# A change to a kernel

A Trainium2 kernel in raw Bass. Each change is traced through the code before it is run; then its result is given, and at the end why.

## The inputs

From the reference program:

~~~python
kernel_name = 'mk_conv_attn_hybrid_d4_conv_nhwc96_r4_de6c17'
~~~

The reference program's inputs, by name, type and shape:

~~~text
x: float32 [32, 56, 56, 24]
L0_conv_ln1_g: float32 [24]
L0_conv_ln1_b: float32 [24]
L0_conv_wq: float32 [24, 24]
L0_conv_wk: float32 [24, 24]
L0_conv_wv: float32 [24, 24]
L0_conv_wo: float32 [24, 24]
L0_conv_bo: float32 [24]
L0_conv_w1: float32 [24, 96]
L0_conv_b1: float32 [96]
L0_conv_w2: float32 [96, 24]
L0_conv_b2: float32 [24]
L0_conv_ln2_g: float32 [24]
L0_conv_ln2_b: float32 [24]
L1_conv_ln_w: float32 [24]
L1_conv_ln_b: float32 [24]
L1_conv_w_in: float32 [24, 96]
L1_conv_b_in: float32 [96]
L1_conv_conv_w: float32 [3, 3, 48, 24]
L1_conv_conv_b: float32 [24]
L2_attn_w1: float32 [48, 24]
L2_attn_bn1_gamma: float32 [48]
L2_attn_bn1_beta: float32 [48]
L2_attn_bn1_mean: float32 [48]
L2_attn_bn1_var: float32 [48]
L2_attn_r: float32 [48, 48]
L2_attn_i: float32 [48, 48]
L2_attn_rb: float32 [48]
L2_attn_ib: float32 [48]
L2_attn_w2: float32 [24, 48]
L2_attn_bn2_gamma: float32 [24]
L2_attn_bn2_beta: float32 [24]
L2_attn_bn2_mean: float32 [24]
L2_attn_bn2_var: float32 [24]
L2_ffn_W1: float32 [96, 24]
L2_ffn_b1: float32 [96]
L2_ffn_W2: float32 [24, 96]
L2_ffn_b2: float32 [24]
L3_attn_w1: float32 [48, 24]
L3_attn_bn1_gamma: float32 [48]
L3_attn_bn1_beta: float32 [48]
L3_attn_bn1_mean: float32 [48]
L3_attn_bn1_var: float32 [48]
L3_attn_r: float32 [48, 48]
L3_attn_i: float32 [48, 48]
L3_attn_rb: float32 [48]
L3_attn_ib: float32 [48]
L3_attn_w2: float32 [24, 48]
L3_attn_bn2_gamma: float32 [24]
L3_attn_bn2_beta: float32 [24]
L3_attn_bn2_mean: float32 [24]
L3_attn_bn2_var: float32 [24]
L3_ffn_W1: float32 [96, 24]
L3_ffn_b1: float32 [96]
L3_ffn_W2: float32 [24, 96]
L3_ffn_b2: float32 [24]
~~~

## The kernel

This version passes the check below. Parts that the changes do not touch are left out, as marked.

~~~python
import numpy as np
from contextlib import ExitStack
import concourse.bass as bass
from concourse import mybir
from concourse.alu_op_type import AluOpType as ALU
F32 = mybir.dt.float32
F16 = mybir.dt.float16
F8 = mybir.dt.float8e5
ACT = mybir.ActivationFunctionType
AX = mybir.AxisListType
B, HW, C = 32, 56, 24
NTOK = HW * HW
QI = 4
NQ = B // QI
RW = 32
WS, SHIFT, NH, DH = 7, 3, 3, 8
L = WS * WS
NW = HW // WS
# ... lines 19 to 21 left out
CI = 48
TR = 8
TT = TR * HW
NT = HW // TR
# ... lines 26 to 37 left out
PADW = HW + 2
KEEP = [("center", 128), ("variance", 128), ("hmask", 3), ("wo", 128),
# ... lines 40 to 49 left out
    at, out = 0, {}
# ... lines 51 to 54 left out
KEEP_AT, KEEP_N = offsets(KEEP)
RAW_AT, RAW_N = offsets(RAW)
RAW_LOADED = RAW_AT["w2"][0]
LN_WIN1, LN_WIN2, LN_CONV, LN_FIRST = 0, 1, 2, 7
def LN_MIX(l):
# ... lines 60 to 80 stand in the diff
                order.append((LN_FFN(l), s))
            if l == 0 and 0 <= s - 2 < NT:
                order.append((LN_MIX(1), s - 2))
            if l == 1 and s < NW:
                order.append((LN_WIN1, s))
    return order
LN_ORDER = _tile_order()
LN_N = len(LN_ORDER)
LN_AT = {t: k for k, t in enumerate(LN_ORDER)}
LN_AT.update({(LN_FIRST, i): i - NW for i in range(NW)})
def ln_count(q, k):
# ... lines 92 to 97 stand in the diff
    which, i = LN_ORDER[k] if k >= 0 else (LN_FIRST, k + NW)
    if which == LN_FIRST:
# ... lines 100 to 125 stand in the diff
def query_bank(u):
    return 6 if u else 5
def key_bank(u):
    return 7 if u else 4
# ... lines 130 to 166 left out
def build_kernel(nc, x, keep, raw, g2, g4, out, nq=NQ):
    ctx = ExitStack()
    with ctx:
        def sb(name, shape, dt=F32):
            return ctx.enter_context(nc.sbuf_tensor(name, shape, dt))
        def sem(name):
            return ctx.enter_context(nc.semaphore(name))
        keep_sb = sb("keep_sb", [128, KEEP_N])
        g2_sb = sb("g2_sb", [120, HALF, 3 * HW])
        turns = sb("turns", [121, 2, 2 * HW])
        terms = sb("terms", [121, 2, 2, CI])
        piece = sb("piece", [121, 2, CHUNK, 2 * HW])
        f1_all = nc.dram_tensor("f1_all", (2, 121, CI * 2 * HW), F32, kind="Internal").ap()
        spike = sb("spike", [128, 1])
        g4_sb = sb("g4_sb", [122, HW, 2, HW])
        clip = sb("clip", [112, 2])
# ... lines 183 to 191 stand in the diff
        ident = sb("ident", [128, 128])
        spread = sb("spread", [128, 128])
        w1 = sb("w1", [128, HID])
        w2 = sb("w2", [HID, RW])
        wconv = sb("wconv", [128, 9, RW])
        mix1 = sb("mix1", [128, 2, QI * CI])
        mix2 = sb("mix2", [YR, 2, 2 * RW])
        ffn1 = sb("ffn1", [128, 2, HC, 128], F8)
        ffn2 = sb("ffn2", [128, 2, HC, 128], F8)
        fb8 = sb("fb8", [128, 2 * (HC + 1)], F8)
        fb = sb("fb", [128, 2 * (HC + 1)])
        bn_bias = sb("bn_bias", [128, 2])
        area_hz = sb("area_hz", [128, 2 * NTOK + 64 * PAIR])
        area_ty = sb("area_ty", [128, HW * PAIR + NTOK + HW * 64])
# ... lines 206 to 208 left out
        ps = ctx.enter_context(nc.psum_tensor("ps", [128, 8, 512], F32))
        def K(name):
            at, n = KEEP_AT[name]
            return keep_sb[:, at:at + n]
# ... lines 213 to 215 left out
        xhc = xh[:, :].rearrange("p (w h) -> p w h", h=64)
# ... lines 217 to 224 left out
        at = 0
        km, at = part(area_h, at, 2, NW, NH * L)
        qk, at = part(area_h, NTOK, 5, NW, PADL)
        qs, ks = qk[:, 0:2], qk[:, 2:5]
        mx, at = part(area_h, at, 2, 2 * NW * NH)
        mxt, at = part(area_h, at, 2, SIDE)
        assert at <= 2 * NTOK
        qm, at = part(area_t, 0, 3, NW, NH * L)
        pt, at = part(area_t, at, 2, 2, 6 * L)
        assert at <= HW * PAIR
        osb, at = part(area_y, 0, 2, TW)
        osn, at = part(area_y, at, 2, TW)
        lns, at = part(area_y, at, TW)
        rec, at = part(area_y, at, TW)
        assert at <= NTOK
# ... lines 240 to 245 left out
        pad = area_t[:, 0:PADW * PADW].rearrange("p (h w) -> p h w", w=PADW)
        yc, at = [None, None], 0
        for g in range(GROUPS):
            yc[g], at = part(area_y, at, QI, CW[g])
        assert at <= NTOK
# ... lines 251 to 259 left out
        m29, at = part(area_t, 0, QI * CI)
        down, at = part(area_t, at, 2, 2 * RW)
        yy = area_h[:, 0:2 * NTOK].rearrange("p (g n) -> p g n", g=2)
        xq8 = area_t[:, 0:NTOK // 4].bitcast(F8)
        at = NTOK // 4
        a16 = area_t[:, at:at + HC * TT].bitcast(F16).rearrange("p (b m n) -> p b m n", b=2, m=HC)
        at += HC * TT
        r16 = area_t[:, at:at + HC * TT // 2].bitcast(F16).rearrange("p (m n) -> p m n", m=HC)
        at += HC * TT // 2
        hq8 = area_t[:, at:at + HC * TT // 2].bitcast(F8).rearrange("p (b m n) -> p b m n", b=2, m=HC)
        at += HC * TT // 2
        o16 = area_t[:, at:at + TT].bitcast(F16).rearrange("p (b n) -> p b n", b=2)
        at += TT
        p16 = area_t[:, at:at + TT // 2].bitcast(F16)
        assert at + TT // 2 <= HW * PAIR
# ... lines 275 to 277 left out
        su_pe, su_ve, su_sc = sem("setup_product"), sem("setup_vector"), sem("setup_root")
        centered, squared, var_made, logged, root, normed = (
            sem("centered"), sem("squared"), sem("variance_made"), sem("variance_logged"),
# ... lines 281 to 294 left out
        border, conved, neg_exped, log1ped, sigmoided, silued, conv_moved, conv_added = (
            sem("border_zeroed"), sem("conv_made"), sem("conv_negative_exp"), sem("conv_log"),
            sem("conv_sigmoid"), sem("silu_done"), sem("silu_at_its_image"), sem("conv_added"))
# ... lines 298 to 304 left out
            sem("mixer_kept_by_vector"))
        f_up, f_half, f_relu, f_hid, f_down, f_out, f_bias, ffn_added = (
            sem("ffn_up"), sem("ffn_up_half"), sem("ffn_relu"), sem("ffn_hidden"), sem("ffn_down"),
            sem("ffn_down_half"), sem("ffn_biased"), sem("ffn_added"))
# ... lines 309 to 314 stand in the diff
            sp.dma_start(area_h[:, 0:RAW_LOADED], raw[:, 0:RAW_LOADED]).then_inc(loaded, 16)
            sp.sem_inc(stored, 1)
            def load(q):
                sp.dma_start(xw[:, :], x[bass.ds(q, 1), :, :].rearrange("a p n -> (a p) n")
                             ).then_inc(x_loaded, 16)
            def store(q):
                for a, b in ((0, NT - 1), (NT - 1, NT)):
                    sp.wait_ge(ffn_added, q * 2 * NT + NT + b)
                    for j in range(QI):
                        sp.dma_start(out[bass.ds(q, 1), C * j:C * j + C, TT * a:TT * b].rearrange("a p n -> (a p) n"),
                                     xs[RW * j:RW * j + C, TT * a:TT * b]).then_inc(stored, 16)
# ... lines 326 to 394 left out
        def _(gp):
# ... lines 396 to 399 left out
            def ones_in_ring():
                gp.sem_inc(passed_gp, 1)
                for jj in range(2):
                    r = slice(64 * jj, 64 * jj + L)
# ... lines 404 to 407 left out
            gp.wait_ge(su_ve, N_SETUP_VE)
# ... lines 409 to 432 left out
            gp.tensor_scalar(back, back, -1.0, None, ALU.mult).then_inc(signs_made, 1)
            gp.wait_ge(signs_made, 3)
            whole = [121, CHUNK, 2 * HW]
            for n in range(2 * CI // CHUNK):
# ... lines 437 to 439 left out
                for u in range(2):
                    gp.tensor_tensor(
                        piece[:, u, :, :], terms[:, l, u, c0:c0 + CHUNK].unsqueeze(2).broadcast_to(whole),
                        turns[:, u, :].unsqueeze(1).broadcast_to(whole), ALU.mult).then_inc(table_made, 1)
# ... lines 444 to 449 left out
            def input_pads():
                gp.memset(xhc[:, 1:HW, HW:64], 0.0)
                gp.memset(xhc[:, 0, HW + 1:64], 0.0)
                gp.tensor_copy(xhc[:, 0, HW:HW + 1], spike[:, :]).then_inc(extra, 1)
            for q in range(nq):
                gp.wait_ge(attended, q * NW + NW)
                gp.sem_inc(passed_gp, 1)
                gp.memset(pad[:, 0:1, :], 0.0)
                gp.memset(pad[:, HW + 1:HW + 2, :], 0.0)
                gp.memset(pad[:, 1:HW + 1, 0:1], 0.0)
                gp.memset(pad[:, 1:HW + 1, HW + 1:HW + 2], 0.0).then_inc(border, 1)
                gp.wait_ge(stored, 1 + q * 32 * QI)
                xv = xw[:, :].rearrange("p (i w a b) -> p i a w b", w=NW, a=WS, b=WS)
                ov = xs[:, :].rearrange("p (h w) -> p h w", w=HW)
                for n_row, i in enumerate(MLP_ORDER):
                    gp.wait_ge(mlp_added, q * NW + n_row + 1)
                    gp.sem_inc(passed_gp, 1)
                    top = WS - SHIFT
                    rows = ((0, WS, WS * i + SHIFT),) if i < NW - 1 else (
                        (0, top, HW - top), (top, WS, 0))
                    cols = ((0, NW - 1, 0, WS, SHIFT), (NW - 1, NW, 0, top, HW - top),
                            (NW - 1, NW, top, WS, 0))
                    for a0, a1, h in rows:
# ... lines 473 to 492 left out
        def mixer_move(stage, j, n):
            bank = bank_of(n)
            if stage == ST_H:
                at = h1[0:121, 0:1, 4 * j:4 * j + 1]
                dst = bass.AP(at.tensor, at.offset, [*at.ap[0:1], [64, 2], [120, CI], [1, 4]])
                return dst, ps[0:121, bank, 0:4 * PAIR].rearrange("p (w a s) -> p a s w", a=2, s=CI)
            if stage == ST_F1:
                return (tt[0:120, :, :, 8 * j:8 * j + 8].rearrange("p r k (s g) -> p (r k) s g", g=2),
                        ps[0:120, bank:bank + 2, 0:TT].rearrange("p g (s n) -> p n s g", n=2 * HW))
            if stage == ST_F2:
                return (zz[j % 2][0:112, :, 0:HALF:HALF - 1].rearrange("p s k -> p k s"),
                        ps[0:112, bank, 0:2 * PAIR].rearrange("p (k s) -> p k s", k=2))
            if stage == ST_I1:
                c = 8 * (j // 2)
                return (vv[0:122, :, CI * (j % 2) + c:CI * (j % 2) + c + 8],
                        ps[0:122, bank, 0:TT].rearrange("p (s n) -> p n s", n=HW))
            return (yy[0:YR, :, :].rearrange("p g (h w) -> p (g h) w", w=HW)[:, :, 4 * j:4 * j + 4],
                    ps[0:YR, bank, 0:TT].rearrange("p (w h) -> p h w", h=2 * HW))
# ... lines 511 to 516 left out
        def _(act):
            act.wait_ge(su_ve, 1)
            act.activation(R("var"), R("var"), ACT.Sqrt).then_inc(su_sc, 1)
            def square(q, which, i):
                k = LN_AT[which, i]
                w = ln_width(which)
# ... lines 523 to 536 stand in the diff
                act.activation(rs[:, k % 2, 0:w], lv[:, k % 2, 0:w], ACT.Exp, scale=-0.5
                               ).then_inc(root, 1)
            def norm(q, which):
                for i in range(NW + 1):
                    if i < NW:
                        square(q, which, i)
                    if i >= 1:
                        invert(q, which, i - 1)
            def window_attention(q):
                for n in range(-8, STEPS + 4):
# ... lines 547 to 573 left out
                    if dw == 1 and 0 <= t - 1 < NW:
                        act.wait_ge(sum_spread, q * NW + t)
                        act.activation(lns, ps[:, 5, 0:TW], ACT.Ln).then_inc(sum_logged, 1)
# ... lines 577 to 579 left out
                        act.activation(rec, lns, ACT.Exp, scale=-1.0).then_inc(sum_inverted, 1)
                    if dw == 1 and 0 <= t + 1 < NW:
# ... lines 582 to 585 left out
                        act.activation(mxt[0:2 * NW * NH, u % 2, :], ps[0:2 * NW * NH, 6, 0:SIDE], ACT.Copy,
                                       scale=-1.0).then_inc(max_kept, 1)
                    if dw == 2 and 0 <= t - 2 < NW:
                        square(q, LN_WIN2, t - 2)
                    if dw == 3 and 0 <= t - 2 < NW:
                        invert(q, LN_WIN2, t - 2)
                square(q, LN_WIN2, NW - 1)
                invert(q, LN_WIN2, NW - 1)
# ... lines 594 to 597 left out
                        act.wait_ge(down_made, q * NW + u // 2 - 1)
                    b = 2 * (u % 3)
                    act.activation(hid[0:HID, u % 4, :, :], ps[0:HID, b:b + 2, 0:TW], ACT.Gelu
                                   ).then_inc(geglu, 1)
# ... lines 602 to 609 stand in the diff
                    k = (q * GROUPS + g) * 2
                    act.wait_ge(conved, q * GROUPS + g + 1)
                    for p in range(2):
                        act.activation(yc[g][:, 2 * p:2 * p + 2, :],
                                       ps[:, 4 * g + 2 * p:4 * g + 2 * p + 2, 0:CW[g]], ACT.Exp, scale=-1.0,
                                       bias=act_bias[:, 0:1]).then_inc(neg_exped, 1)
                    for p in range(2):
                        o = yc[g][:, 2 * p:2 * p + 2, :]
                        act.wait_ge(neg_exped, k + p + 1)
                        act.activation(o, o, ACT.Ln, bias=act_bias[:, 1:2]).then_inc(log1ped, 1)
                    for p in range(2):
                        o = yc[g][:, 2 * p:2 * p + 2, :]
# ... lines 622 to 629 stand in the diff
                for st in range(ST_FFN):
                    for j in range(ST_STEPS[st]):
                        n = step_of(l, st, j)
                        if on_scalar(n):
                            act.wait_ge(filled, q * FILLS + n + 1)
# ... lines 635 to 637 left out
            def ffn(q, l):
                for s in range(FFN_SLOTS):
                    if 0 <= s - 1 < NT:
                        invert(q, LN_FFN(l), s - 1)
                    if l == 0 and 0 <= s - 3 < NT:
                        invert(q, LN_MIX(1), s - 3)
                    if l == 1 and 0 <= s - 1 < NW:
                        invert(q, LN_WIN1, s - 1)
                    if 0 <= s - 2 < NT:
# ... lines 647 to 650 left out
                        act.activation(o16[:, s % 2, :], ps[:, 7, 0:TT], ACT.Copy
                                       ).then_inc(f_out, 1)
                    if 0 <= s - 1 < NT:
                        k = l * NT + s - 1
                        for m in range(HC):
# ... lines 656 to 658 left out
                            act.activation(a16[:, (s - 1) % 2, m, :], ps[:, 4 + m, 0:TT], ACT.Copy
# ... lines 660 to 662 left out
                    if l == 0 and 0 <= s - 2 < NT:
                        square(q, LN_MIX(1), s - 2)
# ... lines 665 to 676 left out
        def _(ve):
            n_su, n_half = [0], [0]
            def su(ins):
                n_su[0] += 1
                ins.then_inc(su_ve, 1)
                ve.wait_ge(su_ve, n_su[0])
            ve.wait_ge(loaded, 32)
            su(ve.tensor_scalar(R("var"), R("var"), EPS, None, ALU.add))
            ve.wait_ge(su_sc, 1)
            su(ve.reciprocal(R("var"), R("var")))
            su(ve.tensor_tensor(R("gamma"), R("gamma"), R("var"), ALU.mult))
            su(ve.tensor_tensor(R("mean"), R("mean"), R("gamma"), ALU.mult))
            su(ve.tensor_tensor(R("beta"), R("beta"), R("mean"), ALU.subtract))
            ve.wait_ge(down_loaded, 48)
            for l in range(2):
                a, b = l * QI * CI, (l + 1) * QI * CI
                su(ve.tensor_tensor(R("mean")[:, a:b], R("m28"), R("beta")[:, a:b], ALU.mult))
                su(ve.tensor_tensor(R("var")[:, a:b], R(f"mix1_{l}"), R("gamma")[:, a:b], ALU.mult))
                su(ve.tensor_tensor(mix1[:, l, :], R("var")[:, a:b], R("mean")[:, a:b], ALU.add))
                a = 2 * QI * CI + l * 2 * RW
                su(ve.tensor_tensor(mix2[:, l, :], down[0:YR, l, :],
                                    R("gamma")[0:YR, a:a + 2 * RW], ALU.mult))
                su(ve.tensor_copy(ffn1[:, l, :, :].rearrange("p m n -> p (m n)"), R(f"ffn1_{l}"),
                                  saturate=False))
                su(ve.tensor_copy(ffn2[:, l, :, :].rearrange("p m n -> p (m n)"), R(f"ffn2_{l}"),
                                  saturate=False))
            ve.wait_ge(m29_loaded, 32)
            for l in range(2):
                su(ve.scalar_tensor_tensor(mix1[:, l, :], m29, float(HW), mix1[:, l, :], ALU.mult, ALU.add))
            su(ve.tensor_reduce(spike[:, :], m29.rearrange("p (j n) -> p n j", j=QI)[:, 0:1, :], AX.X, ALU.add))
            su(ve.tensor_copy(bn_bias[:, :], R("beta")[:, NBN - 2:NBN]))
            su(ve.tensor_scalar(act_bias[:, 0:1], K("cb"), -1.0, None, ALU.mult))
            su(ve.tensor_scalar(act_bias[:, 1:2], K("cb"), 0.0, 1.0, ALU.mult, ALU.add))
            su(ve.tensor_copy(fb8[:, :], R("fb"), saturate=False))
            su(ve.tensor_copy(fb[:, :], fb8[:, :]))
            ve.wait_ge(su_pe, 5)
            su(ve.tensor_scalar(wq[:, :], ps[:, 0, 0:128], float(DH) ** -0.5, None, ALU.mult))
            su(ve.tensor_copy(wk[:, :], ps[:, 0, 128:256]))
            wk28 = wk[:, :].rearrange("p (j n) -> p j n", n=RW)[:, :, 28:29]
            su(ve.tensor_tensor(wk28, wk28, R("m28").rearrange("p (j n) -> p j n", n=CI)[:, :, 0:1], ALU.add))
            wv_of = ps[:, 0, 256:256 + 3 * QI * 2 * VW].rearrange("p (t g jj u n) -> p t u jj g n",
                                                          t=3, g=2, jj=2, u=2)
            for h, (ti, u) in enumerate(((0, 0), (0, 1), (1, 0))):
                su(ve.tensor_copy(wv[:, :, :].rearrange("p jj (g h d) -> p h jj g d", g=2, h=NH)[:, h],
                                  wv_of[:, ti, u, :, :, 0:DH]))
            su(ve.tensor_reduce(w1[:, :].rearrange("p (m n) -> p m n", m=HC),
                                ps[:, 1, 0:HC * 128].rearrange("p (m j n) -> p m n j", m=HC, j=QI),
                                AX.X, ALU.add))
            su(ve.tensor_copy(R("d1")[0:CI, :].rearrange("p (j n) -> p j n", n=RW),
                              ps[0:CI, 1, HC * 128:HC * 128 + RW].unsqueeze(1).broadcast_to([CI, QI, RW])))
            n_win = n_su[0]
            assert n_win == N_WIN, n_win
            ve.wait_ge(su_pe, 6)
            su(ve.tensor_copy(wconv[:, :, :], ps[:, 0, 0:9 * RW].rearrange("p (t n) -> p t n", t=9)))
            assert n_su[0] == N_SETUP_VE, n_su[0]
            def scale(q, which, i, o, **kw):
                k = LN_AT[which, i]
                w = ln_width(which)
                ve.wait_ge(root, ln_count(q, k))
                a, b = ps[:, center_bank(k), 0:w], rs[:, k % 2, 0:w]
                if len(o.shape) == 3:
                    a, b = (v.rearrange("p (h w) -> p h w", w=o.shape[2]) for v in (a, b))
# ... lines 739 to 746 stand in the diff
                scale(q, LN_MIX(l), i,
                      xhc[:, :, TR * i:TR * i + TR].rearrange("p w h -> p h w"))
            def window_attention(q):
                for n in range(-8, STEPS + 5):
# ... lines 751 to 762 left out
                    if dw == 0 and 0 <= t - 2 < NW:
                        sl = slice(TW * (t - 2), TW * (t - 1))
                        ve.wait_ge(projected, q * NW + t - 1)
                        ve.scalar_tensor_tensor(xw[:, sl], ps[:, 5, 0:TW], K("bo"), xw[:, sl],
                                                ALU.add, ALU.add).then_inc(attended, 1)
                    if dw == 0 and 0 <= t - 3 < NW:
                        scale_windows(q, LN_WIN2, t - 3)
                    if dw == 1 and t + 2 < NW:
# ... lines 771 to 774 left out
                        ve.tensor_tensor(
                            km[:, u % 2, :, :].rearrange("p w (h n) -> p w h n", n=L),
                            ks[:, u % 3, :, 0:L].unsqueeze(2).broadcast_to([128, NW, NH, L]),
                            K("hmask").unsqueeze(1).unsqueeze(3).broadcast_to([128, NW, NH, L]),
                            ALU.mult).then_inc(k_masked, 1)
# ... lines 780 to 792 left out
                    if dw == 3 and t + 2 < NW:
# ... lines 794 to 797 left out
                        ve.tensor_tensor(
                            qm[:, u % 3, :, :].rearrange("p w (h n) -> p w h n", n=L),
                            qs[:, u % 2, :, 0:L].unsqueeze(2).broadcast_to([128, NW, NH, L]),
                            K("hmask").unsqueeze(1).unsqueeze(3).broadcast_to([128, NW, NH, L]),
                            ALU.mult).then_inc(q_masked, 1)
                    if dw == 2 and 0 <= t - 1 < NW:
# ... lines 804 to 806 left out
                        ve.tensor_tensor(osn[:, (t - 1) % 2, :], osb[:, (t - 1) % 2, :], rec, ALU.mult
                                         ).then_inc(out_normed, 1)
            def mlp(q):
                for i in range(NW):
                    ve.wait_ge(down_made, q * NW + i + 1)
                    row = MLP_ORDER[i]
                    sl = slice(TW * row, TW * row + TW)
# ... lines 814 to 820 stand in the diff
                        k = (q * GROUPS + g) * 2 + p
                        o = yc[g][:, 2 * p:2 * p + 2, :]
                        ve.wait_ge(sigmoided, k + 1)
                        ve.scalar_tensor_tensor(o, ps[:, 4 * g + 2 * p:4 * g + 2 * p + 2, 0:CW[g]], K("cb"), o,
                                                ALU.add, ALU.mult).then_inc(silued, 1)
                    for c in range(CHUNKS):
                        sl = chunk_rows(g, c)
# ... lines 828 to 837 stand in the diff
                        n = step_of(l, st, j)
                        if not on_scalar(n):
                            ve.wait_ge(filled, q * FILLS + n + 1)
                            if st == ST_F2:
# ... lines 842 to 855 left out
            def ffn(q, l):
                o = l * (HC + 1)
                for s in range(FFN_SLOTS):
                    if s < NT:
                        n = step_of(l, ST_FFN, s)
                        ve.wait_ge(filled, q * FILLS + n + 1)
                        sl = slice(TT * s, TT * s + TT)
                        ve.scalar_tensor_tensor(xs[:, sl], ps[:, 7, 0:TT], bn_bias[:, l:l + 1],
                                                xs[:, sl], ALU.add, ALU.add).then_inc(ve_kept, 1)
                    if 0 <= s - 1 < NT:
                        scale(q, LN_FFN(l), s - 1, xq8[:, TT * (s - 1):TT * s], saturate=False)
                    if l == 0 and 0 <= s - 3 < NT:
                        scale_mix(q, 1, s - 3)
                    if l == 1 and 0 <= s - 1 < NW:
                        scale_windows(q, LN_WIN1, s - 1)
                    if 0 <= s - 2 < NT:
# ... lines 872 to 878 left out
                        sl = slice(TT * (s - 2), TT * (s - 1))
                        ve.tensor_tensor(xs[:, sl], xs[:, sl], p16, ALU.add).then_inc(ffn_added, 1)
                    if 0 <= s - 1 < NT:
# ... lines 882 to 888 left out
                        ve.wait_ge(f_relu, (q * 2 * NT + k + 1) * HC)
                        if k >= 2:
                            ve.wait_ge(f_down, q * 2 * NT + k - 1)
                        ve.sem_inc(passed_ve, 1)
# ... lines 893 to 898 stand in the diff
                scale_windows(q, LN_WIN2, NW - 1)
                mlp(q)
                conv(q)
                for l in range(2):
# ... lines 903 to 905 left out
        def _(pe):
            def mm(o, a, b, start=True, stop=True):
                return pe.matmul(o, a, b, start=start, stop=stop)
            def blocks(bank, w, still, moving):
                for o in range(0, 128, BLOCK):
                    r = slice(o, o + BLOCK)
                    ins = mm(ps[r, bank, 0:w], still[r, r], moving[r, :])
                return ins
            pe.wait_ge(loaded, 32)
            mm(ps[:, 0, 0:128], R("d1"), R("wq")).then_inc(su_pe, 1)
            mm(ps[:, 0, 128:256], R("d1"), R("wk")).then_inc(su_pe, 1)
            mm(ps[:, 0, 256:256 + 3 * QI * 2 * VW], R("d1"), R("wv")).then_inc(su_pe, 1)
            mm(ps[:, 1, 0:HC * 128], R("d2"), R("w1")).then_inc(su_pe, 1)
            mm(ps[0:CI, 1, HC * 128:HC * 128 + RW], R("win")[0:RW, :], R("d3")[0:RW, :]).then_inc(su_pe, 1)
            def conv_weights():
                pe.wait_ge(su_ve, N_WIN)
                mm(ps[:, 0, 0:9 * RW], R("d1")[0:CI, :], R("conv")[0:CI, :]).then_inc(su_pe, 1)
            def keep_busy(bank, n):
                for _ in range(n):
                    mm(ps[:, bank, 0:TT], K("center"), keep_sb[:, 0:TT])
            def center(q, which, i, src):
                k = LN_AT[which, i]
                w = ln_width(which)
                before = user_before(center_bank, k)
                if before is not None:
                    pe.wait_ge(normed, ln_count(q, before))
                blocks(center_bank(k), w, K("center"), src[:, w * i:w * i + w]).then_inc(centered, 1)
            def variance(q, which, i):
                k = LN_AT[which, i]
                w = ln_width(which)
                before = user_before(variance_bank, k)
                pe.wait_ge(squared, ln_count(q, k))
                if before is not None:
                    pe.wait_ge(logged, ln_count(q, before))
                blocks(variance_bank(k), w, K("variance"), sq[:, k % 2, 0:w]).then_inc(var_made, 1)
            def norm(q, which):
                for i in range(-2, NW):
                    if i == 1:
                        conv_weights()
                    if i + 2 < NW:
                        center(q, which, i + 2, xw)
# ... lines 947 to 952 stand in the diff
                blocks(key_bank(0), TW, wk, xt).then_inc(k_made, 1)
                blocks(query_bank(0), TW, wq, xt).then_inc(q_made, 1)
            def window_attention(q):
                def quadrants(bank, still, moving, w, dst):
                    for j in range(QI):
                        g, jj = j // 2, j % 2
                        r = slice(RW * j, RW * j + RW)
                        ins = mm(ps[PADL * jj:PADL * jj + PADL, bank + g, dst:dst + NH * L],
# ... lines 961 to 966 stand in the diff
                for n in range(-8, STEPS + 4):
                    t, dw = n // 4, n % 4
                    k = n + AHEAD
                    if 0 <= k < STEPS:
# ... lines 971 to 994 left out
                    if 0 <= k < STEPS:
# ... lines 996 to 1001 left out
                        for i in range(2):
                            w = 2 * (k % 4) + i
                            for h in range(NH):
                                for g in range(2):
                                    o = NH * L * i + L * h
                                    ins = mm(ps[PADL * g:PADL * g + PADL, 4, L * w:L * w + L],
# ... lines 1008 to 1010 left out
                    if dw == 0 and 1 <= t + 2 < NW:
# ... lines 1012 to 1015 left out
                        if t >= 3:
                            pe.wait_ge(logged, ln_count(q, LN_AT[LN_WIN2, t - 3]))
# ... lines 1018 to 1020 left out
                        if t >= 3:
                            pe.wait_ge(normed, ln_count(q, LN_AT[LN_WIN2, t - 3]))
# ... lines 1023 to 1028 left out
                    if dw == 1 and 0 <= t + 1 < NW:
                        u = t + 1
                        pe.wait_ge(k_kept, q * NW + min(u + 2, NW))
                        for w in range(NW):
                            for jj in range(2):
                                ins = mm(ps[PADL * jj:PADL * jj + L, 7, 2 * C * w:2 * C * w + 2 * C],
# ... lines 1035 to 1038 left out
                        mm(ps[0:2 * NW * NH, 6, 0:SIDE], mx[0:SIDE, u % 2, :], ident[0:SIDE, 0:SIDE]
                           ).then_inc(max_turned, 1)
                    if dw == 3 and 0 <= t - 1 < NW:
                        pe.wait_ge(out_normed, q * NW + t)
                        blocks(5, TW, K("wo"), osn[:, (t - 1) % 2, :]).then_inc(projected, 1)
                    if dw == 2 and 0 <= t - 2 < NW:
# ... lines 1045 to 1047 left out
                        center(q, LN_WIN2, t - 2, xw)
                    if dw == 3 and 0 <= t - 2 < NW:
                        if t + 1 < NW:
                            pe.wait_ge(v_kept, q * NW + t + 2)
                        variance(q, LN_WIN2, t - 2)
            def mlp(q):
                pe.wait_ge(w2_loaded, 16 * HC)
                for i in range(NW + 1):
                    if i < NW:
                        row = MLP_ORDER[i]
                        if i == 1:
                            pe.wait_ge(attended, q * NW + NW)
                            center(q, LN_WIN2, NW - 1, xw)
                            variance(q, LN_WIN2, NW - 1)
                        pe.wait_ge(normed, ln_count(q, LN_AT[LN_WIN2, row]))
                        for p in range(2):
# ... lines 1064 to 1067 left out
                            for jj in range(2):
                                r = slice(64 * p + RW * jj, 64 * p + RW * jj + RW)
                                ins = mm(ps[0:HID, 2 * (u % 3) + jj, 0:TW], w1[r, :],
                                         xh[r, TW * row:TW * row + TW])
                            ins.then_inc(up_made, 1)
                    if i >= 1:
                        i1 = i - 1
                        if i1 >= 2:
                            pe.wait_ge(mlp_added, q * NW + i1 - 1)
                        pe.wait_ge(geglu, q * 2 * NW + 2 * i1 + 2)
                        pe.sem_inc(passed_pe, 1)
                        for j in range(QI):
                            ins = mm(ps[RW * j:RW * j + RW, down_bank(i1), 0:TW], w2[:, :],
# ... lines 1081 to 1089 stand in the diff
                    for c in range(CHUNKS):
                        h = GROUP_AT[g] + CR[g] * c + dy
                        for j in range(QI):
                            r = slice(RW * j, RW * j + RW)
                            ins = mm(ps[RW * c:RW * c + RW, 4 * g + j, 0:CW[g]].rearrange("p (h w) -> p h w", w=HW),
                                     wconv[r, n, :], pad[r, h:h + CR[g], dx:dx + HW], start=n == 0, stop=n == 8)
                    return ins
                def move(g):
                    pe.wait_ge(silued, (q * GROUPS + g + 1) * 2)
                    pe.sem_inc(passed_pe, 1)
                    for c in range(CHUNKS):
                        r = slice(RW * c, RW * c + RW)
                        for j in range(QI):
# ... lines 1103 to 1136 stand in the diff
                for n in range(6, 9):
                    ins = tap(1, n)
# ... lines 1139 to 1153 stand in the diff
                    if k is not None:
                        if on_scalar(k):
                            pe.wait_ge(sc_kept, q * SC_FILLS + scalar_fills(k + 1))
                        else:
                            pe.wait_ge(ve_kept, q * VE_FILLS + vector_fills(k + 1))
                def all_kept(n):
                    if scalar_fills(n):
# ... lines 1161 to 1168 stand in the diff
                    bank_free(n)
                    pe.sem_inc(passed_pe, 1)
                    for i in range(4):
                        w = 4 * j + i
                        for g in range(2):
                            r = slice(64 * g, 64 * g + 64)
                            ins = mm(ps[r, bank_of(n), PAIR * i:PAIR * i + PAIR],
                                     xhc[r, w, :], mix1[r, l, PAIR * g:PAIR * g + PAIR])
# ... lines 1177 to 1179 left out
                for j in range(ST_STEPS[ST_F1]):
# ... lines 1181 to 1183 left out
                    for i in range(4):
                        c, o = 4 * j + i, 2 * HW * i
                        for g in range(2):
                            r = slice(64 * g, 64 * g + HW + 1)
                            ins = mm(ps[0:120, bank_of(n) + g, o:o + 2 * HW], h1[r, c, :], f1s[r, c, :])
# ... lines 1189 to 1191 left out
                def spectrum(k1, bank, o, moving):
                    for r in range(2):
                        for a in range(2):
                            rows = slice(64 * a, 64 * a + HW)
                            b = tt[rows, r, k1:HW - k1 + 1:HW - 2 * k1, :] if moving == 2 else tt[rows, r, k1, :]
                            ins = mm(ps[0:112, bank + 2 * a, o:o + moving * PAIR],
                                     g2_sb[rows, k1, HW - HW * r:3 * HW - HW * r], b, start=r == 0, stop=r == 1)
# ... lines 1199 to 1219 left out
                for j in range(ST_STEPS[ST_I1]):
# ... lines 1221 to 1223 left out
                    for i in range(8):
                        c, o = 8 * (j // 2) + i, HW * i
                        mm(ps[0:64, bank_of(n), o:o + HW], zcols(j % 2, c, 64), f3[0:112, 0, :])
                        ins = mm(ps[64:122, bank_of(n), o:o + HW], zcols(j % 2, c, 2 * HALF), f3[0:112, 1, :])
                    ins.then_inc(filled, 1)
                all_kept(step_of(l, ST_I2))
                for j in range(ST_STEPS[ST_I2]):
# ... lines 1231 to 1233 left out
                    for i in range(4):
                        n2, o = 4 * j + i, 2 * HW * i
                        b = g4_sb[:, n2, :, :].rearrange("p g h -> p (g h)")
                        mm(ps[0:64, bank_of(n), o:o + 2 * HW], vv[0:122, n2, 0:64], b)
                        ins = mm(ps[64:YR, bank_of(n), o:o + 2 * HW], vv[0:122, n2, CI:PAIR], b)
                    ins.then_inc(filled, 1)
                all_kept(step_of(l, ST_FFN))
            def ffn(q, l):
                for s in range(FFN_SLOTS):
                    if s < NT:
# ... lines 1244 to 1247 left out
                        for g in range(2):
                            for a in range(2):
                                o = 64 * g + RW * a
                                ins = mm(ps[o:o + RW, 7, 0:TT], mix2[:, l, RW * a:RW * a + RW],
                                         yy[0:YR, g, TT * s:TT * s + TT])
                        ins.then_inc(filled, 1)
                    if l == 1 and s == NT + 1 and q + 1 < nq:
                        pe.wait_ge(normed, ln_count(q, LN_AT[LN_WIN1, 0]))
                        pe.wait_ge(f_half, (q + 1) * 2 * NT * HC)
                        first_keys(q + 1)
                    if 0 <= s - 1 < NT:
                        variance(q, LN_FFN(l), s - 1)
                    if l == 0 and 0 <= s - 3 < NT:
                        variance(q, LN_MIX(1), s - 3)
                    if l == 1 and 0 <= s - 1 < NW:
                        variance(q, LN_WIN1, s - 1)
                    if 0 <= s - 2 < NT:
# ... lines 1265 to 1272 left out
                        for m in range(HC):
                            ins = mm(ps[:, 7, 0:TT], ffn2[:, l, m, :], hq8[:, i % 2, m, :],
                                     start=m == 0, stop=m == HC - 1)
                        ins.then_inc(f_down, 1)
                    if 0 <= s - 1 < NT:
                        i = s - 1
                        k = q * 2 * NT + l * NT + i
                        if i == 0:
                            keep_busy(4, 2)
                        pe.wait_ge(normed, ln_count(q, LN_AT[LN_FFN(l), i]))
                        for m in range(HC):
# ... lines 1284 to 1286 left out
                            mm(ps[:, 4 + m, 0:TT], ffn1[:, l, m, :], xq8[:, TT * i:TT * i + TT]
                               ).then_inc(f_up, 1)
                    if s < NT:
                        pe.wait_ge(ve_kept, q * VE_FILLS + vector_fills(step_of(l, ST_FFN, s) + 1))
                        center(q, LN_FFN(l), s, xs)
                    if l == 0 and s > NT:
                        keep_busy(4, 1)
                    if l == 0 and 0 <= s - 2 < NT:
                        pe.wait_ge(ffn_added, q * 2 * NT + s - 1)
                        center(q, LN_MIX(1), s - 2, xs)
                    if l == 1 and s < NW:
                        if s == 0:
                            pe.wait_ge(x_loaded, q * 16 + 32)
                        center(q, LN_WIN1, s, xw)
            pe.wait_ge(x_loaded, 16)
            norm(0, LN_FIRST)
            pe.wait_ge(normed, NW)
# ... lines 1304 to 1312 left out
    at, n = offsets(table)
# ... lines 1314 to 1318 left out
def _blocks(a, rows, cols, cw):
    o = np.zeros((QI, RW, a.shape[1], QI, cw), np.float32)
    for j in range(QI):
        o[j, :rows, :, j, :cols] = a[:rows, :, :cols]
# ... lines 1323 to 1333 left out
def _constants():
# ... lines 1335 to 1337 left out
    c["center"] = np.kron(np.eye(QI), m)
# ... lines 1339 to 1342 left out
    c["variance"] = np.kron(np.eye(QI), m)
# ... lines 1344 to 1370 left out
def kernel(**inputs):
# ... lines 1372 to 1376 left out
    x = np.roll(a["x"], (-SHIFT, -SHIFT), (1, 2)).reshape(NQ, QI, NW, WS, NW, WS, C)
    xa = np.zeros((NQ, QI, RW, NW, NW, WS, WS), np.float32)
    xa[:, :, :C] = x.transpose(0, 1, 6, 2, 4, 3, 5)
    region = np.zeros((NW, WS), int)
    region[-1, WS - SHIFT:] = 1
# ... lines 1382 to 1452 left out
~~~

## The check

Each version is built for the chip and then run in the instruction-level simulator with its race detector on. The run must end, and the outputs must be finite and agree with the reference within bounds. A version can fail by a data race, a semaphore race, a deadlock, NaN or inf, wrong values, a read of memory that it has not written, or a refusal by the build. The simulator fills memory that was never written with NaN and refuses most reads of bytes that still belong to an earlier tile. The race detector takes semaphore waits and drains, with what follows from them, as order. Queue order serves between TensorE's matmuls and transposes, except in the row-tile case below; on another engine it does not order a compute instruction's write after an earlier compute instruction's read, whatever the distance. It also counts as data races, when nothing orders them, two engines on one PSUM bank and 32-partition quadrant, reads included; two matmuls from different row tiles of one tiling mode into one bank and quadrant; and two Pool instructions in which different Q7 cores both read or both write the same 16 partitions, the cores being counted from each operand's start partition. A wait on an engine's compute instruction covers its earlier compute instructions. Most reads of SBUF or PSUM bytes last written under another tensor's name are refused, padding included.

## Change 1, to the kernel above

~~~diff
--- before.py
+++ after.py
@@ -60,21 +60,21 @@
     return 3 + 2 * l
 def LN_FFN(l):
     return 4 + 2 * l
-GROUPS, GROUP_AT = 2, [0, 4 * TR]
+GROUPS, GROUP_AT = 2, [0, HW // 2]
 CHUNKS = 4
-CR = [TR, (HW - 4 * TR) // CHUNKS]
+CR = [HW // 2 // CHUNKS] * 2
 CW = [n * HW for n in CR]
 def chunk_rows(g, c):
     at = GROUP_AT[g] + CR[g] * c
     return slice(HW * at, HW * (at + CR[g]))
-def chunks_under(i):
-    if i < CHUNKS:
-        return i + 1
-    return CHUNKS + (TR * i + TR - 1 - GROUP_AT[1]) // CR[1] + 1
 FFN_SLOTS = NT + 3
+NP = 4
+PR = HW // NP
+PT = PR * HW
+PH = PT // 2
 def _tile_order():
-    order = [(LN_WIN2, i) for i in range(NW)] + [(LN_CONV, 0), (LN_CONV, 1)]
-    order += [(LN_CONV, i) for i in range(2, NT)] + [(LN_MIX(0), i) for i in range(NT)]
+    order = [(LN_WIN2, i) for i in range(NW)]
+    order += [(LN_CONV, i) for i in range(NP)] + [(LN_MIX(0), i) for i in range(NP)]
     for l in range(2):
         for s in range(FFN_SLOTS):
             if s < NT:
@@ -92,6 +92,8 @@
     return q * LN_N + NW + k + 1
 def ln_width(which):
     return TW if which in (LN_FIRST, LN_WIN1, LN_WIN2) else TT
+def in_pairs(which):
+    return which in (LN_CONV, LN_MIX(0))
 def two_before(k):
     return k >= 2 or -NW + 2 <= k < 0
 def center_bank(k):
@@ -100,26 +102,23 @@
         return 4 + i % 4
     if which == LN_WIN2:
         return 6
-    if which == LN_CONV:
-        return 4 + i % 3
-    if which == LN_MIX(0):
-        return i % 3
+    assert not in_pairs(which)
     return {LN_MIX(1): 1, LN_WIN1: 1}.get(which, 0)
 def variance_bank(k):
     which, i = LN_ORDER[k] if k >= 0 else (LN_FIRST, k + NW)
     if which == LN_FIRST:
         return 2 + i % 2
-    if which == LN_MIX(0):
-        return 3 if i < CHUNKS else i + 1
-    if which in (LN_WIN2, LN_CONV):
+    assert not in_pairs(which)
+    if which == LN_WIN2:
         return 7
     return {LN_MIX(1): 3, LN_WIN1: 3}.get(which, 2)
 def user_before(bank, k):
-    same = [j for j in range(0 if k >= 0 else -NW, k) if bank(j) == bank(k)]
+    same = [j for j in range(0 if k >= 0 else -NW, k)
+            if not (j >= 0 and in_pairs(LN_ORDER[j][0])) and bank(j) == bank(k)]
     return same[-1] if same else None
 MLP_ORDER = [0, NW - 1] + list(range(1, NW - 1))
 def rows_needed(i):
-    rows = {(h - SHIFT) % HW // WS for h in range(TR * i, TR * i + TR)}
+    rows = {(h - SHIFT) % HW // WS for h in range(PR * i, PR * i + PR)}
     return max(MLP_ORDER.index(w) for w in rows) + 1
 def score_bank(k):
     return 2 if k < AHEAD and k % 2 else 0
@@ -183,9 +182,9 @@
         xw = sb("xw", [128, NTOK])
         xs = sb("xs", [128, NTOK])
         act_bias = sb("act_bias", [128, 2])
-        sq = sb("sq", [128, 2, TT])
-        lv = sb("lv", [128, 2, TT])
-        rs = sb("rs", [128, 2, TT])
+        sq = sb("sq", [128, 2, PT])
+        lv = sb("lv", [128, 2, PT])
+        rs = sb("rs", [128, 2, PT])
         wq = sb("wq", [128, 128])
         wk = sb("wk", [128, 128])
         wv = sb("wv", [128, 2, 2 * C])
@@ -309,6 +308,10 @@
         passed_pe, passed_ve, passed_gp = sem("pe_passed"), sem("vector_passed"), sem("gpsimd_passed")
         N_WIN, N_SETUP_VE = 33, 34
         block = ctx.enter_context(nc.Block())
+        def pair_banks(i):
+            return ps[:, 2 * i:2 * i + 2, 0:PH]
+        def halves(v):
+            return v.rearrange("p (c n) -> p c n", n=PH)
         @block.sync
         def _(sp):
             sp.dma_start(keep_sb[:, :], keep).then_inc(loaded, 16)
@@ -523,14 +526,21 @@
                 act.wait_ge(centered, ln_count(q, k))
                 if two_before(k):
                     act.wait_ge(var_made, ln_count(q, k - 2))
+                if in_pairs(which):
+                    act.activation(halves(sq[:, k % 2, :]), pair_banks(i), ACT.Square).then_inc(squared, 1)
+                    return
                 act.activation(sq[:, k % 2, 0:w], ps[:, center_bank(k), 0:w], ACT.Square
                                ).then_inc(squared, 1)
             def invert(q, which, i):
                 k = LN_AT[which, i]
                 w = ln_width(which)
                 act.wait_ge(var_made, ln_count(q, k))
-                act.activation(lv[:, k % 2, 0:w], ps[:, variance_bank(k), 0:w], ACT.Ln
-                               ).then_inc(logged, 1)
+                if in_pairs(which):
+                    w = PT
+                    act.activation(halves(lv[:, k % 2, :]), pair_banks(i), ACT.Ln).then_inc(logged, 1)
+                else:
+                    act.activation(lv[:, k % 2, 0:w], ps[:, variance_bank(k), 0:w], ACT.Ln
+                                   ).then_inc(logged, 1)
                 if two_before(k):
                     act.wait_ge(normed, ln_count(q, k - 2))
                 act.wait_ge(logged, ln_count(q, k))
@@ -602,8 +612,8 @@
             def conv(q):
                 act.preload_act_table_set("natural_log_exp_and_others")
                 square(q, LN_CONV, 0)
-                for i in range(NT):
-                    if i + 1 < NT:
+                for i in range(NP):
+                    if i + 1 < NP:
                         square(q, LN_CONV, i + 1)
                     invert(q, LN_CONV, i)
                 for g in range(GROUPS):
@@ -622,8 +632,8 @@
                         act.wait_ge(log1ped, k + p + 1)
                         act.activation(o, o, ACT.Exp, scale=-1.0).then_inc(sigmoided, 1)
                 square(q, LN_MIX(0), 0)
-                for i in range(NT):
-                    if i + 1 < NT:
+                for i in range(NP):
+                    if i + 1 < NP:
                         square(q, LN_MIX(0), i + 1)
                     invert(q, LN_MIX(0), i)
             def mixer(q, l):
@@ -739,8 +749,17 @@
                 if kw:
                     ve.sem_inc(passed_ve, 1)
                 ve.tensor_tensor(o, a, b, ALU.mult, **kw).then_inc(normed, 1)
+            def scale_pair(q, which, i, o):
+                k = LN_AT[which, i]
+                ve.wait_ge(root, ln_count(q, k))
+                a, b = (v.rearrange("p (h w) -> p h w", w=HW)
+                        for v in (xs[:, PT * i:PT * i + PT], rs[:, k % 2, :]))
+                ve.tensor_tensor(o, a, b, ALU.mult).then_inc(normed, 1)
             def scale_conv(q, i):
-                scale(q, LN_CONV, i, pad[:, 1 + TR * i:1 + TR * i + TR, 1:1 + HW])
+                scale_pair(q, LN_CONV, i, pad[:, 1 + PR * i:1 + PR * (i + 1), 1:1 + HW])
+            def scale_first(q, i):
+                scale_pair(q, LN_MIX(0), i,
+                           xhc[:, :, PR * i:PR * (i + 1)].rearrange("p w h -> p h w"))
             def scale_windows(q, which, i):
                 scale(q, which, i, xh[:, TW * i:TW * i + TW])
             def scale_mix(q, l, i):
@@ -814,7 +833,7 @@
                     ve.scalar_tensor_tensor(xw[:, sl], ps[:, down_bank(i), 0:TW], K("b2"), xw[:, sl],
                                             ALU.add, ALU.add).then_inc(mlp_added, 1)
             def conv(q):
-                for i in range(NT):
+                for i in range(NP):
                     scale_conv(q, i)
                 for g in range(GROUPS):
                     for p in range(2):
@@ -828,10 +847,8 @@
                         ve.wait_ge(conv_moved, (q * GROUPS + g) * CHUNKS + c + 1)
                         ve.tensor_tensor(xs[:, sl], xs[:, sl], ps[:, 4 * g + c, 0:CW[g]], ALU.add
                                          ).then_inc(conv_added, 1)
-                        if g == 1 and c == 1:
-                            scale_mix(q, 0, 0)
-                for i in range(1, NT):
-                    scale_mix(q, 0, i)
+                for i in range(NP):
+                    scale_first(q, i)
             def mixer(q, l):
                 for st in range(ST_FFN):
                     for j in range(ST_STEPS[st]):
@@ -893,6 +910,9 @@
                         ve.tensor_copy(hq8[:, b, :, :], r16, saturate=False).then_inc(f_hid, 1)
             for i in range(NW):
                 scale_windows(0, LN_FIRST, i)
+            ve.wait_ge(su_pe, 8)
+            su(ve.tensor_copy(wconv[:, :, :], ps[:, 0, 0:9 * RW].rearrange("p (t n) -> p t n", t=9)))
+            su(ve.tensor_copy(mix1[:, :, :], ps[:, 1, 0:2 * QI * CI].rearrange("p (l n) -> p l n", l=2)))
             ve.wait_ge(signs_made, 2)
             for q in range(nq):
                 window_attention(q)
@@ -947,6 +967,8 @@
                     if i >= 0:
                         variance(q, which, i)
                 pe.wait_ge(su_ve, N_SETUP_VE)
+                mm(ps[:, 0, 0:9 * RW], K("center"), wconv.rearrange("p t n -> p (t n)")).then_inc(su_pe, 1)
+                mm(ps[:, 1, 0:2 * QI * CI], K("center"), mix1.rearrange("p l n -> p (l n)")).then_inc(su_pe, 1)
                 pe.wait_ge(pads_ready, 3)
             def first_keys(q):
                 xt = xh[:, 0:TW]
@@ -961,6 +983,8 @@
                                  still[r, w, :], moving[r, w, :])
                     return ins
                 pe.wait_ge(normed, q * LN_N + NW)
+                if q == 0:
+                    pe.wait_ge(su_ve, N_SETUP_VE + 2)
                 pe.wait_ge(ring_ready, 2 * q + 2)
                 if q >= 1:
                     pe.wait_ge(f_out, q * 2 * NT)
@@ -1081,9 +1105,25 @@
                                      hid[0:HID, (2 * i1 + j // 2) % 4, j % 2, :])
                         ins.then_inc(down_made, 1)
             def conv(q):
+                def center_pair(which, i):
+                    for p in range(2):
+                        r = slice(64 * p, 64 * p + 64)
+                        for c in range(2):
+                            at = PT * i + PH * c
+                            ins = mm(ps[64 * c:64 * c + 64, 2 * i + p, 0:PH], K("center")[r, r], xs[r, at:at + PH])
+                    ins.then_inc(centered, 1)
+                def variance_pair(which, i):
+                    k = LN_AT[which, i]
+                    pe.wait_ge(squared, ln_count(q, k))
+                    for c in range(2):
+                        r = slice(64 * c, 64 * c + 64)
+                        for p in range(2):
+                            ins = mm(ps[64 * p:64 * p + 64, 2 * i + c, 0:PH], K("variance")[r, r],
+                                     sq[r, k % 2, PH * p:PH * p + PH])
+                    ins.then_inc(var_made, 1)
                 def center_conv(i):
                     pe.wait_ge(reordered, q * NW + rows_needed(i))
-                    center(q, LN_CONV, i, xs)
+                    center_pair(LN_CONV, i)
                 def tap(g, n):
                     dy, dx = n // 3, n % 3
                     pe.sem_inc(passed_pe, 1)
@@ -1103,34 +1143,28 @@
                             ins = mm(ps[RW * j:RW * j + RW, 4 * g + c, 0:CW[g]], ident[r, r], yc[g][r, j, :])
                         ins.then_inc(conv_moved, 1)
                 def center_mix(i):
-                    pe.wait_ge(conv_added, q * GROUPS * CHUNKS + chunks_under(i))
-                    center(q, LN_MIX(0), i, xs)
-                def variance_mix(i):
-                    pe.wait_ge(conv_added, q * GROUPS * CHUNKS + max(CHUNKS, variance_bank(LN_AT[LN_MIX(0), i]) + 1))
-                    variance(q, LN_MIX(0), i)
+                    pe.wait_ge(conv_added, q * GROUPS * CHUNKS + max(CHUNKS, 2 * i + 2))
+                    center_pair(LN_MIX(0), i)
                 center_conv(0)
                 center_conv(1)
+                variance_pair(LN_CONV, 0)
+                center_conv(2)
+                variance_pair(LN_CONV, 1)
                 pe.wait_ge(mlp_added, q * NW + NW)
-                center_conv(2)
-                variance(q, LN_CONV, 0)
-                for i in range(3, 6):
-                    variance(q, LN_CONV, i - 2)
-                    center_conv(i)
-                variance(q, LN_CONV, 4)
+                center_conv(3)
                 pe.wait_ge(border, q + 1)
-                pe.wait_ge(normed, ln_count(q, LN_AT[LN_CONV, 3]))
+                pe.wait_ge(normed, ln_count(q, LN_AT[LN_CONV, 1]))
                 tap(0, 0)
-                center_conv(6)
+                variance_pair(LN_CONV, 2)
                 tap(0, 1)
-                variance(q, LN_CONV, 5)
                 tap(0, 2)
-                variance(q, LN_CONV, 6)
+                variance_pair(LN_CONV, 3)
                 for n in range(3, 9):
                     if n == 6:
-                        pe.wait_ge(normed, ln_count(q, LN_AT[LN_CONV, 4]))
+                        pe.wait_ge(normed, ln_count(q, LN_AT[LN_CONV, 2]))
                     ins = tap(0, n)
                 ins.then_inc(conved, 1)
-                pe.wait_ge(normed, ln_count(q, LN_AT[LN_CONV, NT - 1]))
+                pe.wait_ge(normed, ln_count(q, LN_AT[LN_CONV, 3]))
                 for n in range(6):
                     tap(1, n)
                 move(0)
@@ -1139,15 +1173,13 @@
                 ins.then_inc(conved, 1)
                 center_mix(0)
                 center_mix(1)
+                variance_pair(LN_MIX(0), 0)
+                move(1)
+                variance_pair(LN_MIX(0), 1)
                 center_mix(2)
-                pe.wait_ge(conv_added, q * GROUPS * CHUNKS + CHUNKS)
-                keep_busy(3, 2)
-                variance_mix(0)
-                move(1)
-                for i in range(1, NT):
-                    variance_mix(i)
-                    if i + 2 < NT:
-                        center_mix(i + 2)
+                center_mix(3)
+                variance_pair(LN_MIX(0), 2)
+                variance_pair(LN_MIX(0), 3)
             def mixer(q, l):
                 def bank_free(n):
                     k = step_before(n)
@@ -1161,8 +1193,10 @@
                         pe.wait_ge(sc_kept, q * SC_FILLS + scalar_fills(n))
                     pe.wait_ge(ve_kept, q * VE_FILLS + vector_fills(n))
                 f3 = K("f3").rearrange("p (r n) -> p r n", r=2)
-                keep_busy(5, 2)
-                pe.wait_ge(normed, ln_count(q, LN_AT[LN_MIX(l), NT - 1]))
+                if l == 0:
+                    pe.wait_ge(normed, ln_count(q, LN_AT[LN_MIX(0), 0]))
+                keep_busy(5 if l else 1, 2)
+                pe.wait_ge(normed, ln_count(q, LN_AT[LN_MIX(l), NT - 1 if l else NP - 1]))
                 pe.wait_ge(extra, q * 2 + l + 1)
                 for j in range(ST_STEPS[ST_H]):
                     n = step_of(l, ST_H, j)
~~~

### Trace

1. The hunks in order.
 - Conv groups become 28+28 rows (`CR` = 7, `CW` = 392). New constants: `NP`=4, `PR`=14, `PT`=784, `PH`=392. LN_CONV and LN_MIX(0) shrink from 7 to 4 tiles.
 - `in_pairs`; the bank functions exclude pairs; `user_before` skips pairs; `rows_needed` uses 14 rows.
 - `sq`, `lv`, `rs` grow to 2×784.
 - `pair_banks`, `halves`; scalar `square`/`invert` use banks 2i, 2i+1.
 - Vector `scale_pair` multiplies `xs` itself by `rs`.
 - Vector setup rewrites `wconv` and `mix1` from banks 0 and 1; TensorE adds two products (`su_pe` 7 and 8) and a wait on `su_ve` 36.
 - TensorE conv is rescheduled with `center_pair`/`variance_pair`; `keep_busy` in the mixer moves to bank 1 for l=0.

2. Layout. `center_pair` reads partitions 64p.., columns PT·i+PH·c, and writes partitions 64c.. of bank 2i+p. Square puts bank 2i+p at `sq` columns PH·p. `variance_pair` reads partitions 64c.., columns PH·p, and writes partitions 64p.. of bank 2i+c. Ln lays bank 2i+c at columns PH·c. Image pair p, chunk c therefore returns to partition 64p, column PH·c, which is the layout of `xs`. 392 fp32 fit a 512-column bank.

3. Do two row tiles meet in one bank? Center: bank 2i only from row tile 0, bank 2i+1 only from row tile 64. Variance: bank 2i+c only from row tile 64c. Each bank keeps one row tile, with two column tiles on different partitions. The Trainium skill's PSUM page forbids different row tiles of one tiling mode on one bank and quadrant at the same time. This closes.

4. Banks at conv entry. The last MLP trip waits `geglu` at 2·8 per q, so the hid banks 0 to 5 are read. Centers 0, 1, 2 use banks 0 to 5. Center 3 uses 6 and 7 after `mlp_added`. `down_bank`'s body is left out; the old code put banks 4 and 5 before that wait and 6 and 7 after it, which agrees. Rows needed: i=0 uses windows 7, 0, 1, count 3; i=1 gives 5; i=2 gives 7; i=3 gives 8. Each fits the MLP order.

5. Center against Square, then variance over the same bank: `variance_pair` waits `squared` k, so the read is over. Ln waits `var_made` k. tap(0,·) overwrites banks 0 to 3 after `normed` of CONV 1, which follows `root`, hence both Ln reads. tap(1,·) overwrites 4 to 7 after `normed` of CONV 3.

6. Pad rows. Tiles 0 and 1 fill rows 1 to 28. tap(0,n) at c=3 reads rows 21+dy to 27+dy: dy=0 ends at 27, dy=1 at 28, dy=2 at 29. The n==6 wait on CONV 2 covers 29. Group 1 starts after CONV 3. Both are covered.

7. Circular wait in conv? TensorE: c0 c1 v0 c2 v1 c3, wait normed 1, tap, v2, two taps, v3. ScalarE: s0 s1 i0 s2 i1 s3 i2 i3. normed 1 needs i1, which needs v1. s2 needs v0, s3 needs v1. i2 needs v2 and normed 0. No cycle.

8. MIX(0). `center_mix` waits: i=0 and 1 at 4, i=2 at 6, i=3 at 8. VectorE's adds finish chunks 0-3, 4-5 and 6-7, freeing banks 0-3, 4-5 and 6-7 and completing the needed `xs` rows. v0 waits for s0, which ScalarE issues after its group-1 work; that work waits only on `conved`, already given. move(1) needs `silued` 4, independent of MIX. v1 needs s1, issued before i0. c2 then needs 6 adds, which follow move(1). VectorE reaches `scale_first` after all eight. No cycle.

9. `scale_pair` reads `xs` on VectorE. Are same-engine writes ordered? For MIX: adds, then `conv_added`, TensorE wait, `centered`, `squared`, `var_made`, `root`, wait. For the later overwrite: the conv add waits `conv_moved`, issued after TensorE waited `normed` CONV 3; the FFN add waits `filled`, after `normed` MIX(0) NP-1. GpSimd's writes come through `reordered` by the same chain.

10. Scratch reuse. `sq` parity: Square waits `var_made` k-2. `rs`: Exp waits `normed` k-2. `lv`: Ln of k follows `var_made` k, which follows `squared` k, issued after Exp k-2, and a wait covers earlier instructions. All are ordered.

11. Is the uncentered product still right? C is applied to the weights instead: (Cx)W = x(CW) for symmetric C, and per-token rs commutes with it where channels share it. Row 28 carries a constant and row 29 the spike; `C·mix1` keeps those rows only if the center matrix is identity there. Its lines are left out. For l=1 the data is already centered, and C·C = C. No printed line contradicts identity on the spare rows, but this remains the value risk.

12. Setup. `su_pe` reaches 5, then 6, then 8; VectorE waits 8. TensorE waits `su_ve` 34 first, so `wconv` and `mix1` are written and banks 0 and 1 read out. Widths 288 and 384 fit. LN_FIRST uses banks 2 to 7 and `first_keys(0)` banks 4 and 5. Window attention waits 36 before touching bank 0. `wconv.rearrange` is called on the tensor rather than on a slice, unlike `w1[:, :].rearrange`; whether the handle has it is not shown.

13. Mixer start: `keep_busy(1,2)` follows `normed` of MIX(0) 0, so Ln has left bank 1. The first real step waits `normed` of NP-1, freeing all banks. FFN tiles lose their earlier pair users in `user_before`; `all_kept` after that `normed` wait covers them. `yc` takes 2·4·392 = 3136 = `NTOK`, so the assert holds. `sq`, `lv`, `rs` grow by 8064 bytes per partition; the total cannot be formed.

14. Forecast: no printed line yields a race or cycle. The riskiest new access is VectorE's direct read of `xs` against later adds, closed by `pe.wait_ge(normed, ln_count(q, LN_AT[LN_CONV, 3]))` before `move`. Residual risk lies in the center matrix's spare rows, the handle's `rearrange`, and space. A pass is the likelier result.

Verdict before the run: it passes the check (chance of passing: 75 in 100).

### Result

The version passed the check. It also gave the right result on a Trainium2 chip.

## Why change 1 passed

A near version failed with a data race:

~~~text
PsumBankConflict: PSUM bank conflict (core 0): PE WRITE(ps) and the earlier Activation READ(ps) both use PSUM bank 5, partitions 0-31, and nothing orders them: the earlier instruction is Activation instruction #178 and engine PE is only synchronized with Activation instructions through #177.
Prior Instruction I-1856 : ACT Activation wait:S[variance_made]>=23 out=[dt.float32@lv_set:[[1568, 128], [1, 784]]] in=[dt.float32@ps_set+2048:[[4096, 128], [512, 2], [1, 392]], 0, 1, 0] func=ActivationFunctionType.Ln  update:S[variance_logged]++1
[cut]
~~~

From that version to this one:

~~~diff
--- before.py
+++ after.py
@@ -1194,5 +1194,7 @@
                     pe.wait_ge(ve_kept, q * VE_FILLS + vector_fills(n))
                 f3 = K("f3").rearrange("p (r n) -> p r n", r=2)
-                keep_busy(5, 2)
+                if l == 0:
+                    pe.wait_ge(normed, ln_count(q, LN_AT[LN_MIX(0), 0]))
+                keep_busy(5 if l else 1, 2)
                 pe.wait_ge(normed, ln_count(q, LN_AT[LN_MIX(l), NT - 1 if l else NP - 1]))
                 pe.wait_ge(extra, q * 2 + l + 1)
~~~

The fragile place is the filler matmul pair at the mixer's start. MIX(0) variances now land in all eight banks. ScalarE reads them with one `ACT.Ln` over `pair_banks(i)`, possibly still running when TensorE reaches the mixer.

The near version issued `keep_busy(5, 2)` right after `variance_pair(LN_MIX(0), 3)`, before any wait on `normed`. Its message names the `Ln` at `+2048`, which with 512 elements a bank is banks 4 and 5. `variance_made>=23` is `ln_count(0, 14)`, since 8 + 14 + 1 = 23, and k = 14 is MIX(0) tile 2. TensorE was synchronised with Activation only through the instruction before it.

This version moves the l=0 filler to bank 1 and first waits for `normed` of `LN_AT[LN_MIX(0), 0]`, value 21 at q = 0. That multiply waits for `root`, whose Exp waits for `logged`, so tile 0's `Ln` over banks 0 and 1 is complete. Later MIX(0) tiles use banks 2 to 7. For l=1 bank 5 stays, as in the passing kernel; its protection lies partly in left-out FFN lines.

The deciding rule is the check's, restated by the message: two engines on one bank and quadrant need an order. The Trainium skill's PSUM page says the chip raises an error there, reads included.

The trace in hindsight. The forecast was right. Step 13 decided it: "`keep_busy(1,2)` follows `normed` of MIX(0) 0, so Ln has left bank 1" is the line the near version lacked. Recounted and correct: rows needed 3, 5, 7, 8; `center_mix` waits 4, 4, 6, 8; widths 288 and 384; `yc` 3136; growth 8064 bytes.

Step 14 names the direct `xs` read as the riskiest access; it is closed, but the run that failed was at the filler of step 13. Step 4 rested on the left-out `down_bank`, step 11 on the left-out center matrix, step 12 on the handle's `rearrange`, and step 13 could not form the space total. The pass settles the build and space doubts and, within the check's bounds, the values; the right result on the chip agrees for the values.

To carry over. When a change spreads PSUM reads over more banks, recheck every filler matmul that follows: its bank needs a wait that covers the last read by another engine, placed before the filler and not after it.
